# A change to a kernel

A Trainium2 kernel in raw Bass. Each change is traced through the code before it is run; then its result is given, and at the end why.

## The inputs

From the reference program:

~~~python
kernel_name = 'mk_prb_d2_jaxref_r4_d24a75'
~~~

The reference program's inputs, by name, type and shape:

~~~text
L0_attn_x: float32 [2, 2048, 256]
L0_attn_Wq: float32 [256, 256]
L0_attn_bq: float32 [256]
L0_attn_Wk: float32 [256, 256]
L0_attn_bk: float32 [256]
L0_attn_Wv: float32 [256, 256]
L0_attn_bv: float32 [256]
L0_attn_gamma: float32 [256]
L0_attn_beta: float32 [256]
L0_ffn_Wr: float32 [256, 8]
L0_ffn_br: float32 [8]
L0_ffn_W1: float32 [8, 256, 256]
L0_ffn_b1: float32 [8, 256]
L0_ffn_W2: float32 [8, 256, 256]
L0_ffn_b2: float32 [8, 256]
L1_attn_w_qkv: float32 [256, 768]
L1_attn_w_proj: float32 [256, 256]
L1_ffn_router_weight: float32 [16, 256]
L1_ffn_e_bias: float32 [16]
L1_ffn_gate_w: float32 [16, 128, 256]
L1_ffn_up_w: float32 [16, 128, 256]
L1_ffn_down_w: float32 [16, 256, 128]
L1_ffn_sh_gate_w: float32 [256, 256]
L1_ffn_sh_up_w: float32 [256, 256]
L1_ffn_sh_down_w: float32 [256, 256]
~~~

## The kernel

This version passes the check below. Parts that the changes do not touch are left out, as marked.

~~~python
from contextlib import ExitStack
import concourse.bass as bass
from concourse import mybir
P = 128
ALU = mybir.AluOpType
ACT = mybir.ActivationFunctionType
AX = mybir.AxisListType
F32 = mybir.dt.float32
BF16 = mybir.dt.bfloat16
I32 = mybir.dt.int32
U32 = mybir.dt.uint32
class Steps:
    def __init__(self, eng, sem, base=0):
        self.eng, self.sem, self.base, self.n = eng, sem, base, 0
    def __call__(self, ins):
        self.n += 1
        ins.then_inc(self.sem, 1)
        self.eng.wait_ge(self.sem, self.base + self.n)
# ... lines 19 to 24 left out
    def __init__(self, eng, sem, lanes, base=0):
        self.eng, self.sem, self.base, self.n = eng, sem, base, 0
        self.last = [0] * lanes
# ... lines 28 to 31 left out
        self.last[lane] = self.n
# ... lines 33 to 35 left out
def staggered(eng, count, depth, stages, turn=2):
# ... lines 37 to 42 left out
def wait(eng, sem, value):
    if not (isinstance(value, int) and value <= 0):
        eng.wait_ge(sem, value)
def over(ap, n):
    return ap.unsqueeze(2).to_broadcast([ap.shape[0], ap.shape[1], n])
def row_sums(nc, lanes, parts):
    tt = nc.vector.tensor_tensor
# ... lines 50 to 65 left out
    for l, _ in each:
        lanes.join(l)
def square_sums(nc, lanes, parts):
    tt = nc.vector.tensor_tensor
# ... lines 70 to 81 left out
    for l, _, _, _ in each:
        lanes.join(l)
def exact_root(nc, step, a, y, w):
    tt, ts, stt = nc.vector.tensor_tensor, nc.vector.tensor_scalar, nc.vector.scalar_tensor_tensor
# ... lines 86 to 103 left out
def first_weights(nc, w, C, E, ctx):
    K = C // P
    sb = lambda name, shape: ctx.enter_context(nc.sbuf_tensor(name, shape, F32))
# ... lines 107 to 111 left out
    w_in = nc.alloc_semaphore(name="b_w_in")
    def load(eng):
        eng.dma_start(wr[:], w["Wr"].rearrange("(k p) e -> p k e", p=P)).then_inc(w_in, 16)
        eng.dma_start(br[:], w["br"].unsqueeze(0)).then_inc(w_in, 16)
        for dst, name in ((wq, "Wq"), (wk, "Wk"), (wv, "Wv")):
            eng.dma_start(dst[:], w[name].rearrange("(k p) n -> p k n", p=P)).then_inc(w_in, 16)
        for dst, name in ((bq, "bq"), (bk, "bk")):
            eng.dma_start(dst[:], w[name].rearrange("(k p) -> p k", p=P),
                          allow_slow_non_contiguous=True).then_inc(w_in, 16)
        eng.dma_start(bv[:], w["bv"].unsqueeze(0).to_broadcast([P, C])).then_inc(w_in, 16)
    return (wq, wk, wv, bq, bk, bv, wr, br, w_in), load
def norm_and_project(nc, x_dram, xn_dram, mask_dram, kbias_dram, w, shared, load_ahead, qs_dram, ks_dram, vs_dram, ffn_dram, B, T, C, HEADS,
                     HV, ctx):
    sb = lambda name, shape, dt=F32: ctx.enter_context(nc.sbuf_tensor(name, shape, dt))
    ps = lambda name, shape, dt=F32: ctx.enter_context(nc.psum_tensor(name, shape, dt))
    sem = lambda name: nc.alloc_semaphore(name=name)
    K = C // P
    TT = 4
    CH = TT * P
    NT = B * T // P
    HT = NT // B
    N = B * T // CH
    NB = N // B
    D = C // HEADS
    E = w["Wr"].shape[1]
    SLOTS = 2
    NQ = vs_dram.shape[0] // B
    HQ = HEADS // NQ
# ... lines 140 to 145 left out
    q0 = sb("ln_q0", [P, 4, C])
# ... lines 147 to 150 left out
    SUM, NM, VAR, ROOT, REC, NSH, NSL, ZS, MASK = range(9)
# ... lines 152 to 176 left out
    chain, quotient_chain, sum_chain = sem("ln_chain"), sem("ln_quotient"), sem("ln_sum_chain")
# ... lines 178 to 198 left out
    with nc.Block() as block:
        @block.sync
        def _(sp):
# ... lines 202 to 218 left out
            def store(c):
                b, u = divmod(c, NB)
                for i in range(4):
                    sp.wait_ge(parts_ok, c * 4 + (i + 1))
                    dst = (qs_dram, ks_dram)[i // 2]
                    m = i % 2
                    hi, mid, lo = (parts[:, i, p:p + 1, :] for p in range(3))
                    dst = dst[:, :, u * CH:(u + 1) * CH][b * C + m * P:b * C + m * P + P]
                    if i < 2:
                        rows = ((0, 3, parts[:, i]), (3, 2, parts[:, i, 0:2]), (5, 1, hi))
                    else:
                        rows = ((0, 3, hi.to_broadcast([P, 3, CH])), (3, 2, mid.to_broadcast([P, 2, CH])), (5, 1, lo))
# ... lines 231 to 248 left out
            HB = kbias_dram.shape[0] // B
            for b in range(B):
                dst = kbias_dram[b * HB:(b + 1) * HB].rearrange("h (t p) -> t h p", p=P)
                sp.dma_start(dst, kb[b * HT:(b + 1) * HT].unsqueeze(1).to_broadcast([HT, HB, P])).then_inc(stored, 16)
            sp.wait_ge(stored, 16 * (N + 1 + B))
            sp.wait_ge(va_out, 16 * NQ * N)
# ... lines 255 to 259 left out
        def _(pool):
# ... lines 261 to 266 left out
            nc.gpsimd.memset(va[:, :, :, D:D + 1], 1.0).then_inc(va_set, 1)
            def low(t0):
                for t in (t0, t0 + 1):
                    pool.wait_ge(nhi_ok, t + 1)
                    nc.gpsimd.tensor_tensor(lo[:, t % 4, :], q0[:, t % 4, :], hi[:, t % 4, :], ALU.subtract).then_inc(nlo_ok, 1)
            def last_part(c):
                for i in range(4):
                    pool.wait_ge(mid_ok, c * 4 + (i + 1))
                    nc.gpsimd.tensor_tensor(parts[:, i, 2, :], r[:, i, :], parts[:, i, 1, :], ALU.subtract).then_inc(parts_ok, 1)
# ... lines 276 to 284 left out
        def _(pe):
            pe.wait_ge(ident_ok, 1)
            def turn(n):
# ... lines 288 to 357 left out
        def _(act):
# ... lines 359 to 365 left out
            def quotient(t0):
                for t in (t0, t0 + 1):
                    act.wait_ge(root_ok, t // HT + 1)
                    wait(act, xn_ok, t - 3)
                    nc.scalar.activation(q0[:, t % 4, :], c_[:, t, :], ACT.Copy, scale=st[:, REC, t:t + 1]).then_inc(quot_ok, 1)
# ... lines 371 to 374 left out
            def take(c):
# ... lines 376 to 384 left out
            def hidden(c):
                b = c // NB
# ... lines 387 to 394 left out
            def take_values(c):
                if c == 0:
                    act.wait_ge(va_set, 1)
                wait(act, va_out, c * (16 * NQ))
                for i in range(2):
                    act.wait_ge(vb_ok, c * 2 + (i + 1))
                    nc.scalar.activation(va[:, 2 * i:2 * i + 2, :, 0:D], vb[:, i].rearrange("p t (h d) -> p t h d", d=D),
# ... lines 402 to 411 left out
            for c in range(N):
                take(c)
# ... lines 414 to 424 left out
        def _(dve):
            step = Steps(dve, chain)
# ... lines 427 to 437 left out
            def variances(b):
                of = [slice(i * HT // 2, (i + 1) * HT // 2) for i in range(2)]
                square_sums(nc, sums, [(acc[:, q], sq[:, o], st[:, SUM, q]) for q, o in zip(quarters[b], of)])
                ts(st[:, VAR, half[b]], st[:, SUM, half[b]], 1.0 / C, 1e-5, ALU.mult, ALU.add).then_inc(var_ok, 1)
            def roots(b):
# ... lines 443 to 446 left out
                step(nc.vector.reciprocal(st[:, REC, s], st[:, ROOT, s]))
                step(ts(st[:, 9, s], st[:, ROOT, s], 4097.0, None, ALU.mult))
                step(tt(st[:, 10, s], st[:, 9, s], st[:, ROOT, s], ALU.subtract))
                step(tt(st[:, NSH, s], st[:, 10, s], st[:, 9, s], ALU.subtract))
                stt(st[:, NSL, s], st[:, NSH, s], -1.0, st[:, ROOT, s], ALU.mult, ALU.subtract).then_inc(root_ok, 1)
                dve.wait_ge(root_ok, b + 1)
            def quotient(t0):
                pair = [(i, t0 + i, (t0 + i) % 4) for i in range(2)]
                for i, t, b in pair:
                    dve.wait_ge(quot_ok, t + 1)
                    ts(hi[:, b, :].bitcast(I32), q0[:, b, :].bitcast(I32), -4096, None,
# ... lines 458 to 469 left out
                for i, t, b in pair:
                    lanes.join(i)
                    stt(x[:, t, :], pr[:, i, :], st[:, REC, t:t + 1], q0[:, b, :], ALU.mult, ALU.add).then_inc(xn_ok, 1)
# ... lines 473 to 480 left out
            def split(c):
                for i in range(4):
                    dve.wait_ge(hi_ok, c * 4 + (i + 1))
                    wait(dve, parts_ok, (c - 1) * 4 + i + 1 if c else 0)
                    tt(r[:, i, :], qf[:, i, :], parts[:, i, 0, :], ALU.subtract).then_inc(r_ok, 1)
            def biased(c):
                wait(dve, va_ok, c * 2)
                for i in range(2):
                    dve.wait_ge(pv_ok, c * 4 + (i + 1))
                    tt(vb[:, i], pv[:, i], bv[:].unsqueeze(1).to_broadcast([P, 2, C]), ALU.add).then_inc(vb_ok, 1)
            def output(c):
                b = c // NB
                if c % NB == 0:
# ... lines 494 to 498 left out
                for i in range(2):
                    dve.wait_ge(pv_ok, c * 4 + (2 + i + 1))
                    stt(fo[:, c % 2, 2 * i:2 * i + 2, :], pv[:, i], 0.5,
                        b2h[:, b:b + 1, :].to_broadcast([P, 2, C]), ALU.mult, ALU.add).then_inc(fo_ok, 1)
# ... lines 503 to 514 left out
            for c in range(N):
                if c == NB:
# ... lines 517 to 523 left out
                elif c == 1:
                    variances(1)
                elif c == 2:
                    roots(1)
                elif c == N - 2:
                    zero_sums(0)
                elif c == N - 1:
# ... lines 531 to 535 left out
            dve.wait_ge(turned, 1)
            ts(kb[:], pg[0:NT, 0:P], -1.0, 2.0 ** 32, ALU.add, ALU.mult).then_inc(kb_ok, 1)
def attention(nc, qs_dram, ks_dram, vs_dram, kbias_dram, mask_dram, att_dram, slots_dram, B, T, C, HEADS, HV, ctx):
    sb = lambda name, shape, dt=F32: ctx.enter_context(nc.sbuf_tensor(name, shape, dt))
    ps = lambda name, shape, dt=F32: ctx.enter_context(nc.psum_tensor(name, shape, dt))
    sem = lambda name: nc.alloc_semaphore(name=name)
    D = C // HEADS
    HQ = 4
    NQ = B * HEADS // HQ
    QB = 512
    NB = T // QB
    KT = T // P
    R0, R1 = 6 * D + 1, 6 * D + 4
    NEG = -2.0 ** 32
    BF16_ONES = 0x3F803F80
# ... lines 551 to 558 stand in the diff
    for qb in range(NB):
        d = 4 * qb
        for kt in range(d):
            groups.append((qb, [(kt, 0, 512, 0)]))
        groups.append((qb, [(d, 0, 512, 0)]))
        groups.append((qb, [(d + 1, 128, 384, 0), (d + 3, 384, 128, 384)]))
        groups.append((qb, [(d + 2, 256, 256, 0)]))
    NG, N1 = len(groups), len(first)
    ends = [i for i, f in enumerate(first) if f[2] + f[3] == (f[1] + 1) * P]
# ... lines 568 to 602 stand in the diff
    prob = sb("c_prob", [P, NP, HQ, QB])
    osb = sb("c_osb", [P, QB])
    idf = sb("c_idf", [P, P])
    idb = sb("c_idb", [P, P], BF16)
    negk = sb("c_negk", [P, P], BF16)
    cut = sb("c_cut", [P, W1])
    spare = sb("c_spare", [P, 2, W1])
# ... lines 610 to 617 stand in the diff
    pf = ps("c_pf", [P, NF, W1])
# ... lines 619 to 625 stand in the diff
    const_v = sem("c_const_v")
    score_ok = sem("c_score_ok")
    exp_ok = sem("c_exp_ok")
    values_ok = sem("c_values_ok")
    first_ok = sem("c_first_ok")
    max_ok = sem("c_max_ok")
    split_ok = sem("c_split_ok")
    mturn_ok = sem("c_mturn_ok")
    mtake_ok = sem("c_mtake_ok")
    rows_in = sem("c_rows_in")
    take_ok = sem("c_take_ok")
    turn_ok = sem("c_turn_ok")
    att_ok = sem("c_att_ok")
    chain = sem("c_chain")
    chain2 = sem("c_chain2")
    att_out = sem("c_att_out")
    spare_ok = sem("c_spare_ok")
    NZ, XW = 24, slots_dram.shape[1]
    NSLOT = slots_dram.shape[0] // P
    TOP_K = 4
# ... lines 646 to 686 stand in the diff
            nc.gpsimd.memset(idb[:], 0.0)
            nc.gpsimd.memset(cut[:], 0.0)
            nc.gpsimd.memset(negk[:], 0.0).then_inc(const_p, 1)
            pool.wait_ge(const_p, 1)
            for t in (idf, idb):
                nc.gpsimd.affine_select(out=t[:], in_=t[:], compare_op=ALU.not_equal, fill=1.0, base=0,
                                        pattern=[[-1, P]], channel_multiplier=1)
            nc.gpsimd.affine_select(out=cut[:, W1 - P:], in_=cut[:, W1 - P:], compare_op=ALU.is_ge, fill=NEG, base=0,
                                    pattern=[[-1, P]], channel_multiplier=1)
            nc.gpsimd.affine_select(out=negk[:], in_=negk[:], compare_op=ALU.is_ge, fill=NEG, base=0,
                                    pattern=[[1, P]], channel_multiplier=-1).then_inc(const_p, 1)
            pool.wait_ge(const_p, 2)
            nc.gpsimd.memset(ka[6 * D:].rearrange("p a b t -> p (a b t)").bitcast(U32), BF16_ONES).then_inc(const_v, 1)
            pool.wait_ge(const_v, 2)
            nc.gpsimd.memset(zero[:], 0.0).then_inc(zero_ok, 1)
            pool.wait_ge(zero_ok, 1)
            for g in range(NSLOT // NZ):
                if g:
                    pool.wait_ge(filled, 16 * g)
                nc.gpsimd.iota(zero[:].bitcast(I32)[:, :, C:C + 1], pattern=[[P, NZ], [1, 1]], base=B * T * TOP_K + g * NZ * P,
                               channel_multiplier=1).then_inc(zero_ok, 1)
                pool.wait_ge(zero_ok, g + 2)
                pool.dma_start(slots_dram.rearrange("(n p) c -> p n c", p=P)[:, g * NZ:(g + 1) * NZ, :], zero[:]).then_inc(filled, 16)
            for n in range(NQ):
                pool.wait_ge(att_ok, n * NB + NB)
                pool.dma_start(att_dram[:, n:n + 1], att[:, n:n + 1]).then_inc(att_out, 16)
            pool.wait_ge(att_out, 16 * NQ)
            pool.wait_ge(filled, 16 * (NSLOT // NZ))
        @block.tensor
# ... lines 716 to 790 stand in the diff
            nc.vector.memset(mx[:], 0.0).then_inc(const_v, 1)
# ... lines 792 to 844 stand in the diff
    ps = lambda name, shape, dt=F32: ctx.enter_context(nc.psum_tensor(name, shape, dt))
    sem = lambda name: nc.alloc_semaphore(name=name)
    K, TT = C // P, 4
    CH = TT * P
    NCH = T // CH
    NQ = 4
    G = sb("d_gamma", [P, C])
    Bt = sb("d_beta", [P, C])
    ident = sb("d_ident", [P, P])
    chunk_view = lambda t: t[:].rearrange("p a b -> p (a b)").rearrange("p (s t c) -> p s t c", s=2, t=TT)
    x, ff, x1, y1 = (chunk_view(t) for t in spare)
    xn = sb("d_xn", [P, 2, TT, C])
    at = sb("d_at", [P, 2, NQ, TT, C // NQ])
    o = sb("d_o", [P, 2, TT, C])
# ... lines 859 to 861 left out
    NR, E = prob.shape[1], prob.shape[2]
    NP = C // 32
    L = T // M
# ... lines 865 to 879 left out
    chain = [sem(f"d_chain{i}") for i in range(4)]
# ... lines 881 to 885 left out
    turn_ok = sem("d_turn_ok")
    x1_out = [sem(f"d_x1_out{i}") for i in range(2)]
    y1_out = [sem(f"d_y1_out{i}") for i in range(2)]
    N, DEPTH = B * NCH, 6
    place = lambda a, u, s: a.rearrange("(n p) c -> p n c", p=P)[:, bass.ds((u + s * NCH) * TT, TT), :]
    with nc.Block() as block:
        @block.sync
        def _(sp):
            sp.dma_start(G[:], gamma.unsqueeze(0).to_broadcast([P, C])).then_inc(w_in, 16)
            sp.dma_start(Bt[:], beta.unsqueeze(0).to_broadcast([P, C])).then_inc(w_in, 16)
            sp.dma_start(w[:], wqkv.rearrange("(k p) n -> p k n", p=P)).then_inc(wp_in, 16)
            sp.dma_start(rw[:], router_w.rearrange("(k p) e -> p k e", p=P)).then_inc(wp_in, 16)
            def load_attention(n, u, s):
                wait(sp, o_ok, n - 1)
                sp.dma_start(xn[:, s], place(xn_dram, u, s)).then_inc(in_ok[s], 16)
                for q in range(NQ):
                    sp.dma_start(at[:, s, q], att_dram[:, s * NQ + q, bass.ds(u * TT, TT), :]).then_inc(in_ok[s], 16)
# ... lines 903 to 913 left out
        def _(pool):
# ... lines 915 to 919 left out
            def add_beta(n, u, s):
                pool.wait_ge(gm_ok, n + 1)
                nc.gpsimd.tensor_tensor(o[:, s], o[:, s], Bt[:].unsqueeze(1).to_broadcast([P, TT, C]),
# ... lines 923 to 925 left out
        def _(act):
            def root(i):
                def body(n, u, s):
                    act.wait_ge(var_ok[i], n + 1)
                    nc.scalar.activation(rt[:, i, s], va[:, i, s], ACT.Sqrt).then_inc(root_ok[i], 1)
                return body
            def take(n, u, s):
                act.wait_ge(turn_ok, n + 1)
# ... lines 934 to 936 left out
            def take_queries(n, u, s):
                for i in range(2):
                    act.wait_ge(pq_ok, n * 4 + (i + 1))
                    nc.scalar.activation(QT[:, s * K + i, bass.ds(u * CH, CH)], pq[:, i, :], ACT.Copy,
                                         scale=0.25).then_inc(q_ok, 1)
            def take_values(n, u, s):
                for i in range(2):
                    act.wait_ge(pv_ok, n * 2 + (i + 1))
                    dst = V1[:, s, :, bass.ds(u * TT + 2 * i, 2), :].rearrange("p q t e -> p t q e")
                    nc.scalar.copy(dst, pv[:, i].rearrange("p t (q e) -> p t q e", q=NP)).then_inc(v_ok, 1)
# ... lines 947 to 952 left out
            staggered(act, N, DEPTH, [(5, take_queries), (2, root(1)), (0, root(0)), (2, store),
                                      (5, take_values), (4, take), (4, store_normed)])
# ... lines 955 to 958 left out
            nc.scalar.activation(prob[:], pl[:], ACT.Sigmoid).then_inc(prob_ok, 1)
        @block.tensor
        def _(pe):
            pe.wait_ge(id_ok, 1)
            def turn(n, u, s):
# ... lines 964 to 968 left out
                mm.then_inc(turn_ok, 1)
            def products(n, u, s):
# ... lines 971 to 989 left out
                for t in range(TT):
                    for k in range(K):
                        mm = nc.tensor.matmul(pl[:, bass.ds((u + s * NCH) * TT + t, 1), :][:, 0], xs[:, s, k, t * P:(t + 1) * P],
# ... lines 993 to 995 left out
            staggered(pe, N, DEPTH, [(4, turn), (5, products)])
        @block.vector
        def _(dve):
            dve.wait_ge(w_in, 32)
            tt, ts = nc.vector.tensor_tensor, nc.vector.tensor_scalar
            def steps(i, n, per_chunk):
                return Steps(dve, chain[i], n * per_chunk)
            def statistics(step, src, i, s, eps):
# ... lines 1004 to 1009 left out
                tt(diff, me, mo, ALU.subtract)
# ... lines 1011 to 1015 left out
            def normalise(step, src, dst, i, s, n):
# ... lines 1017 to 1036 left out
            def normed_attention(n, u, s):
                normalise(steps(1, n, 5), o[:, s], o[:, s], 0, s, n).then_inc(normed, 1)
                dve.wait_ge(normed, n + 1)
                tt(o[:, s], o[:, s], G[:].unsqueeze(1).to_broadcast([P, TT, C]), ALU.mult).then_inc(gm_ok, 1)
# ... lines 1041 to 1048 left out
            def second_norm(n, u, s):
                wait(dve, turn_ok, n - 1)
                wait(dve, y1_out[s], u * 16)
                normalise(steps(3, n, 5), x1[:, s], y1[:, s], 1, s, n).then_inc(y1_ok, 1)
            def take_products(n, u, s):
                for i in range(4):
# ... lines 1055 to 1057 left out
                    else:
                        dve.wait_ge(pq_ok, n * 4 + (i + 1))
                        src = pq[:, i % 2, :]
                        nc.vector.tensor_copy(KT[:, s * K + i - 2, bass.ds(u * CH, CH)], src).then_inc(k_ok, 1)
                    dst = (QL, KL)[i // 2][:, s * K + i % 2, bass.ds(u * (CH // L), CH // L)]
# ... lines 1063 to 1065 left out
def landmarks(nc, QL, KL, qbd, KS, kb, KTb, Vb, VTb, T, M, D, NPR, ctx):
    sb = lambda name, shape, dt=F32: ctx.enter_context(nc.sbuf_tensor(name, shape, dt))
    ps = lambda name, shape, dt=F32: ctx.enter_context(nc.psum_tensor(name, shape, dt))
    sem = lambda name: nc.alloc_semaphore(name=name)
# ... lines 1070 to 1077 left out
    mx, sm, cm = (sb(f"l_{n}", [P, NPR]) for n in ("mx", "sm", "cm"))
# ... lines 1079 to 1081 left out
    chain, chain_p = sem("l_chain"), sem("l_chain_p")
# ... lines 1083 to 1085 left out
    tt, ts = nc.vector.tensor_tensor, nc.vector.tensor_scalar
    with nc.Block() as block:
        @block.gpsimd
        def _(pool):
# ... lines 1090 to 1094 left out
            nc.gpsimd.affine_select(out=hm[:], in_=hm[:], compare_op=ALU.is_ge, fill=0.0, base=D - 1,
                                    pattern=[[D, H8]], channel_multiplier=-1).then_inc(hm_ok, 1)
# ... lines 1097 to 1122 left out
        def _(act):
            act.wait_ge(d_ok, 1)
            nc.scalar.activation(e2[:], d2[:], ACT.Exp).then_inc(e_ok, 1)
# ... lines 1126 to 1130 left out
        def _(dve):
# ... lines 1132 to 1141 left out
            tt(d2[:], p2[:], over(mx[:], M), ALU.subtract).then_inc(d_ok, 1)
# ... lines 1143 to 1145 left out
            tt(e2[:], e2[:], over(sm[:], M), ALU.mult).then_inc(k2_ok, 1)
# ... lines 1147 to 1156 left out
def kernel3(nc, qbd, KT, V1, tbd, e_bias, comb, rank, picked, GR, TOPG, TOPK, SCALE, T, M, NPR, ctx):
    sb = lambda name, shape, dt=F32: ctx.enter_context(nc.sbuf_tensor(name, shape, dt))
    ps = lambda name, shape, dt=F32: ctx.enter_context(nc.psum_tensor(name, shape, dt))
    sem = lambda name: nc.alloc_semaphore(name=name)
    NT = T // P
    HT = T // 2
# ... lines 1163 to 1184 left out
    NR, E = comb.shape[1], comb.shape[2]
    EG = E // GR
# ... lines 1187 to 1191 left out
    chain, r_in, picked_ok = sem("r_chain"), sem("r_in"), sem("r_picked_ok")
    DEPTH = 4
    with nc.Block() as block:
# ... lines 1195 to 1216 left out
        def _(pe):
# ... lines 1218 to 1228 left out
            def turn(n, bm, r):
# ... lines 1230 to 1237 left out
            def values(n, bm, r):
# ... lines 1239 to 1268 left out
        def _(dve):
# ... lines 1270 to 1272 left out
            groups = sc[:].rearrange("p t (g i) -> p t g i", i=EG)
# ... lines 1274 to 1292 left out
            def count(val, n, items):
                for i0 in items:
                    for after in (True, False):
                        part = []
# ... lines 1297 to 1347 left out
            def divide(n, bm, r):
# ... lines 1349 to 1357 left out
                dst = tbd[:, bass.ds(n, 1), :][:, 0]
# ... lines 1359 to 1365 left out
def inverse(nc, KTb, Vb, VTb, tbd, W, comb, rank, picked, place, share, owner, rows_dram, xrows, slots_dram, early, TOPK, NPR, ITERS,
            ctx):
    sb = lambda name, shape, dt=F32: ctx.enter_context(nc.sbuf_tensor(name, shape, dt))
    ps = lambda name, shape, dt=F32: ctx.enter_context(nc.psum_tensor(name, shape, dt))
    sem = lambda name: nc.alloc_semaphore(name=name)
    NG, M = NPR // 4, VTb.shape[2]
    two = [slice(h * M, (h + 1) * M) for h in range(2)]
    At, X = (sb(f"i_{n}", [P, NPR, M]) for n in ("At", "X"))
# ... lines 1374 to 1376 left out
    NR, E = comb.shape[1], comb.shape[2]
    NT = owner.shape[1]
    C = xrows.shape[2] - 16
    chain = sem("r_chain2")
# ... lines 1381 to 1387 left out
    full, ends, start = (sb(f"r_{n}", [P, E]) for n in ("full", "ends", "start"))
    one_e = sb("r_one_e", [P, E])
    by = sb("r_by", [P, NR, E])
    placef = sb("r_placef", [P, TOPK, NR])
    before = sb("r_before", [1, NT, E])
# ... lines 1393 to 1395 left out
    pm = ps("i_pm", [P, 2 * NG, 4 * P])
# ... lines 1397 to 1399 left out
    rows_in = [sem(f"r_rows_in{i}") for i in range(2)]
    with nc.Block() as block:
# ... lines 1402 to 1443 left out
        def _(pe):
            def iteration(it):
                plan = ((KTb, Vb), (Vb, KTb), (At, X), (At, X), (VTb, B3), (B3, VTb))
# ... lines 1447 to 1474 left out
            for n in range(NPR):
                for h in two:
                    mm = nc.tensor.matmul(pm[h, 0, n * 32:(n + 1) * 32], VTb[h, n, :], tbd[h, n, :], start=True, stop=True,
                                          tile_position=(h.start, h.start))
# ... lines 1479 to 1554 left out
def kernel1(nc, QT, KS, W, wproj, x1_dram, x2_dram, load_ahead, place, xrows, slots_dram, early, B, T, C, M, D, ctx):
    sb = lambda name, shape, dt=F32: ctx.enter_context(nc.sbuf_tensor(name, shape, dt))
    ps = lambda name, shape, dt=F32: ctx.enter_context(nc.psum_tensor(name, shape, dt))
    sem = lambda name: nc.alloc_semaphore(name=name)
# ... lines 1559 to 1561 left out
    NT = T // P
    N, DEPTH = B * NT, 8
# ... lines 1564 to 1571 left out
    mx, sm, rs = (sb(f"k_{n}", [P, 2, H]) for n in ("mx", "sm", "rs"))
# ... lines 1573 to 1578 left out
    po = ps("k_po", [P, 512])
    id0, id_ok, hm_ok, w_in, kbd_ok, chain_p, max_ok, sum_ok = (
# ... lines 1581 to 1587 left out
    at = lambda a, n, u, s: a.rearrange("(n p) c -> n p c", p=P)[bass.ds(u + s * NT, 1)][0]
    with nc.Block() as block:
        @block.sync
        def _(sp):
            sp.dma_start(wp[:], wproj.rearrange("(k p) n -> p k n", p=P)).then_inc(w_in, 16)
            load_ahead(sp)
            def load(n, u, s):
                wait(sp, x2_ok, n - 1)
                sp.dma_start(x1[:, s], at(x1_dram, n, u, s)).then_inc(x_in[s], 16)
# ... lines 1597 to 1628 left out
        def _(pe):
# ... lines 1630 to 1642 left out
            def turn(n, u, s):
# ... lines 1644 to 1648 left out
            def values(n, u, s):
# ... lines 1650 to 1703 left out
def expert_weights(nc, gw, uw, dw, sgw, suw, sdw, C, I, E, NSH, ctx):
    sb = lambda name, shape: ctx.enter_context(nc.sbuf_tensor(name, shape, F32))
    gu = sb("x_gu", [P, C // P, E + NSH, 2 * I])
    d = sb("x_d", [P, E + NSH, C])
    w_in = nc.alloc_semaphore(name="x_w_in")
    def load(eng):
        for e0, n, gs, us, ds in ((0, E, gw, uw, dw), (E, NSH, sgw, suw, sdw)):
            for k in range(C // P):
                eng.dma_start(gu[:, k, e0:e0 + n, 0:I], gs[k * P:(k + 1) * P]).then_inc(w_in, 16)
                eng.dma_start(gu[:, k, e0:e0 + n, I:2 * I], us[k * P:(k + 1) * P]).then_inc(w_in, 16)
            eng.dma_start(d[:, e0:e0 + n, :], ds).then_inc(w_in, 16)
    return gu, d, w_in, load
def experts(nc, turned_dram, gu, d, w_in, share, owner, y4_space, acc_space, slots_dram, parts_dram, x2_dram, out_dram, N, C, I, E, NSH,
            TOPK, ctx):
    sb = lambda name, shape, dt=F32: ctx.enter_context(nc.sbuf_tensor(name, shape, dt))
    sem = lambda name: nc.alloc_semaphore(name=name)
    K, CH, TT = C // P, 512, 4
    NCH, NR = N // CH, N // P
    NS = owner.shape[1]
# ... lines 1723 to 1739 left out
    ps = ctx.enter_context(nc.psum_tensor("x_ps", [P, 8, CH], F32))
    pg = ps[:, 0:4].rearrange("p (s i) n -> p s i n", i=2)
    py = ps[:, 4:8].rearrange("p (s b) (t c) -> p s (b t) c", s=2, c=C)
# ... lines 1743 to 1759 left out
    NQ = NCH * NSH
    with nc.Block() as block:
# ... lines 1762 to 1898 left out
        def _(dve):
# ... lines 1900 to 1926 left out
            def add_residual(c):
# ... lines 1928 to 1931 left out
                for i in range(2):
                    at = slice(2 * i, 2 * i + 2)
# ... lines 1934 to 1950 left out
def two_layers(nc, x, Wq, bq, Wk, bk, Wv, bv, gamma, beta, Wr, br, W1, b1, W2, b2, w_qkv, w_proj, router_wT, e_bias,
               gate_w, up_w, down_w, sh_gate_w, sh_up_w, sh_down_w, out):
    B, T, C = x.shape
    N = B * T
    HEADS, HV = 16, 32
    DA = C // HEADS
    NQ = B * HEADS // 4
# ... lines 1958 to 1960 left out
    I = gate_w.shape[2]
# ... lines 1962 to 1971 left out
    att = dram("s_att", [P, NQ, T // P, 4 * DA])
# ... lines 1973 to 1981 left out
    rows = lambda a: a.rearrange("c s t -> (c s) t")
# ... lines 1983 to 2042 left out
    I = a['L1_ffn_gate_w'].shape[1]
# ... lines 2044 to 2060 left out
~~~

## The check

Each version is built for the chip and then run in the instruction-level simulator with its race detector on. The run must end, and the outputs must be finite and agree with the reference within bounds. A version can fail by a data race, a semaphore race, a deadlock, NaN or inf, wrong values, a read of memory that it has not written, or a refusal by the build. The simulator fills memory that was never written with NaN and refuses most reads of bytes that still belong to an earlier tile.

## Change 1, to the kernel above

~~~diff
--- before.py
+++ after.py
@@ -551,8 +551,8 @@
     W1 = 512
     NF, NS = 3, 3
     first = []
-    for hh in range(HQ):
-        for qt in range(KT):
+    for qt in range(KT):
+        for hh in range(HQ):
             for i, k0 in enumerate(range(0, (qt + 1) * P, W1)):
                 first.append((hh, qt, k0, min(W1, (qt + 1) * P - k0), i))
     groups = []
@@ -568,35 +568,46 @@
     last = [max(g for g in range(NG) if groups[g][0] == qb) for qb in range(NB)]
     LAG, NP = 2, 3
     assert NG % NP == 0
-    FROM, TO = 2, NG - 3
     cost1 = [f[3] + 64 for f in first]
     width = [sum(p[2] for p in g[1]) + 64 for g in groups]
-    def plan(with_first):
-        steps, done, spent, passed = [], 0, 0, 0
-        for g in range(NG):
+    done_at = [max(i for i, f in enumerate(first) if f[1] // 4 == qb) for qb in range(NB)]
+    def lead(s):
+        return min(0.52, 0.21 + 0.6 * s)
+    def plan():
+        steps, done, spent, passed, waiting = [], 0, 0.0, 0.0, []
+        def first_steps(due):
+            nonlocal done, spent
+            while done < NQ * N1 and spent + cost1[done % N1] / sum(cost1) / 2 <= due:
+                m, i = divmod(done, N1)
+                steps.append(("first", m, i, 0))
+                spent += cost1[i] / sum(cost1)
+                done += 1
+                if i in done_at:
+                    steps.append(("max", m, done_at.index(i), 0))
+                    waiting.append((len(steps), m, done_at.index(i)))
+        for j in range(NQ * NG + LAG + 1):
+            n, g = divmod(j, NG)
             for hh in range(HQ):
-                steps.append(("score", g, hh))
-                if with_first and FROM <= g < TO:
-                    passed += width[g]
-                    due = sum(cost1) * passed / (HQ * sum(width[FROM:TO]))
-                    while done < N1 and spent + cost1[done] / 2 <= due:
-                        steps.append(("first", done, 0))
-                        spent += cost1[done]
-                        done += 1
-            if with_first and g == TO:
-                steps.append(("max", 0, 0))
-            if with_first and g == TO + 1:
-                steps.append(("rows", 0, 0))
-            if g >= LAG:
-                steps.append(("values", g - LAG, 0))
-                if g - LAG in last:
-                    steps.append(("take", last.index(g - LAG), 0))
-            if g >= LAG + 1 and g - LAG - 1 in last:
-                steps.append(("turn", last.index(g - LAG - 1), 0))
-        assert done == (N1 if with_first else 0)
-        steps += [("values", g, 0) for g in range(NG - LAG, NG)] + [("take", NB - 1, 0), ("turn", NB - 1, 0)]
+                if n < NQ:
+                    first_steps(passed + lead(passed))
+                if waiting and (len(steps) >= waiting[0][0] + 6 or n == NQ):
+                    _, m, qb = waiting.pop(0)
+                    steps.append(("rows", m, qb, 0))
+                if n < NQ:
+                    steps.append(("score", n, g, hh))
+                    passed += width[g] / sum(width) / HQ
+            if LAG <= j < NQ * NG + LAG:
+                vn, vg = divmod(j - LAG, NG)
+                steps.append(("values", vn, vg, 0))
+                if vg in last:
+                    steps.append(("take", vn, last.index(vg), 0))
+            if j >= LAG + 1:
+                tn, tg = divmod(j - LAG - 1, NG)
+                if tg in last:
+                    steps.append(("turn", tn, last.index(tg), 0))
+        assert done == NQ * N1 and not waiting
         return steps
-    prologue = [("first", i, 0) for i in range(N1)] + [("max", 0, 0), ("rows", 0, 0)]
+    steps = plan()
     qa = sb("c_qa", [P, 2, HQ, T], BF16)
     ka = sb("c_ka", [P, 2, HQ, T], BF16)
     vh = sb("c_vh", [P, 2, KT, HQ, HV])
@@ -610,8 +621,8 @@
     mx = sb("c_mx", [P, HQ, KT, T // W1])
     nm = sb("c_nm", [P, HQ, KT])
     nr = sb("c_nr", [P, HQ, KT])
-    msp = sb("c_msp", [P, HQ, 3, KT], BF16)
-    mT = sb("c_mT", [6 * KT, 2, P], BF16)
+    msp = sb("c_msp", [P, HQ, 3, 4], BF16)
+    mT = sb("c_mT", [12 * HQ, P], BF16)
     maskq = sb("c_maskq", [P, NQ, KT])
     rec = sb("c_rec", [P, 4, HQ])
     att = sb("c_att", [P, NQ, KT, HQ * D])
@@ -619,7 +630,7 @@
     pst = ps("c_pst", [P, NS, QB])
     po = ps("c_po", [P, QB])
     pm = ps("c_pm", [P, QB])
-    qk_in = [sem(f"c_qk_in{h}") for h in range(HQ)]
+    qk_in = [[sem(f"c_qk_in{i}_{h}") for h in range(HQ)] for i in range(2)]
     v_in = [sem(f"c_v_in{i}") for i in range(2)]
     mask_in = sem("c_mask_in")
     const_p = sem("c_const_p")
@@ -646,41 +657,34 @@
     zero = sb("c_zero", [P, NZ, XW])
     zero_ok, filled = sem("c_zero_ok"), sem("c_filled")
     pmb = pm[:].bitcast(BF16)
-    def quads(eng, body):
-        for n in range(NQ):
-            body(n, n % 2, plan(n < NQ - 1), n // 2)
-    def beside(n, steps):
-        return n + 1 if ("max", 0, 0) in steps else n
     with nc.Block() as block:
         @block.sync
         def _(sp):
             def load(m, s):
                 for hh in range(HQ):
                     h = m * HQ + hh
-                    sp.dma_start(qa[0:6 * D, s, hh, :], qs_dram[bass.ds(h * (6 * D), 6 * D)]).then_inc(qk_in[hh], 16)
-                    sp.dma_start(ka[0:6 * D, s, hh, :], ks_dram[bass.ds(h * (6 * D), 6 * D)]).then_inc(qk_in[hh], 16)
+                    sp.dma_start(qa[0:6 * D, s, hh, :], qs_dram[bass.ds(h * (6 * D), 6 * D)]).then_inc(qk_in[s][hh], 16)
+                    sp.dma_start(ka[0:6 * D, s, hh, :], ks_dram[bass.ds(h * (6 * D), 6 * D)]).then_inc(qk_in[s][hh], 16)
                     sp.dma_start(ka[6 * D:6 * D + 1, s, hh, :],
-                                 kbias_dram[bass.ds(m * HQ + hh, 1)]).then_inc(qk_in[hh], 16)
+                                 kbias_dram[bass.ds(m * HQ + hh, 1)]).then_inc(qk_in[s][hh], 16)
                 sp.dma_start(vh[:, s], vs_dram[bass.ds(m, 1)][0]).then_inc(v_in[s], 16)
-            def rows(m, s):
-                sp.wait_ge(mtake_ok, m + 1)
+            def rows(m, qb):
+                sp.wait_ge(mtake_ok, m * NB + qb + 1)
                 for hh in range(HQ):
-                    r = (hh % 2) * 3 * KT
-                    sp.dma_start(qa[R0:R1, s, hh, :].rearrange("c (t n) -> c t n", n=P),
-                                 mT[r:r + 3 * KT, hh // 2, :]).then_inc(rows_in, 16)
+                    sp.dma_start(qa[R0:R1, m % 2, hh, qb * QB:(qb + 1) * QB].rearrange("c (t n) -> c t n", n=P),
+                                 mT[12 * hh:12 * hh + 12, :]).then_inc(rows_in, 16)
             for n in range(NQ):
                 b = n * HQ // HEADS
                 sp.dma_start(maskq[:, n], mask_dram[:, b * KT:(b + 1) * KT]).then_inc(mask_in, 16)
             sp.wait_ge(const_v, 2)
             load(0, 0)
-            rows(0, 0)
-            def body(n, s, steps):
-                if n:
-                    sp.wait_ge(values_ok, n * NG)
-                load(n + 1, 1 - s)
-                rows(n + 1, 1 - s)
-            for n in range(NQ - 1):
-                body(n, n % 2, plan(True))
+            load(1, 1)
+            for kind, n, a, hh in steps:
+                if kind == "rows":
+                    rows(n, a)
+                elif kind == "values" and a == NG - 1 and n + 2 < NQ:
+                    sp.wait_ge(values_ok, (n + 1) * NG)
+                    load(n + 2, n % 2)
         @block.gpsimd
         def _(pool):
             nc.gpsimd.memset(idf[:], 0.0)
@@ -716,75 +720,69 @@
         def _(pe):
             pe.wait_ge(const_p, 2)
             pe.wait_ge(const_v, 2)
-            def first_step(m, s, i):
-                hh, qt, k0, kn, _ = first[i]
-                if qt == 0:
-                    pe.wait_ge(qk_in[hh], m * 48 + 48)
-                wait(pe, max_ok, m * N1 + max(i - (NF - 1), 0))
-                nc.tensor.matmul(pf[:, i % NF, 0:kn], qa[0:R0, s, hh, qt * P:(qt + 1) * P], ka[0:R0, s, hh, k0:k0 + kn],
-                                 start=True, stop=True).then_inc(first_ok, 1)
-            def run(n, m, s, sm, steps, turn):
-                for kind, a, hh in steps:
-                    if kind == "first":
-                        first_step(m, sm, a)
-                    elif kind == "rows":
-                        pe.wait_ge(split_ok, m + 1)
-                        if n is not None:
-                            pe.wait_ge(att_ok, n * NB + (NB - 1))
-                        for i in range(2):
-                            mm = nc.tensor.transpose(pmb[0:6 * KT, i * P:(i + 1) * P],
-                                                     msp[:, 2 * i:2 * i + 2].rearrange("p h c t -> p (h c t)"), idb[:])
-                        mm.then_inc(mturn_ok, 1)
-                    elif kind == "score":
-                        if a == 0 and hh == 0:
-                            pe.wait_ge(rows_in, n * 64 + 64)
-                        qb, pieces = groups[a]
-                        u = a * HQ + hh
-                        wait(pe, exp_ok, n * (NG * HQ) + max(u - (NS - 1), 0))
-                        for kt, q0, qn, at in pieces:
-                            diag = kt >= 4 * qb
-                            mm = nc.tensor.matmul(pst[:, u % NS, at:at + qn], ka[0:R1, s, hh, kt * P:(kt + 1) * P],
-                                                  qa[0:R1, s, hh, qb * QB + q0:qb * QB + q0 + qn],
-                                                  start=True, stop=not diag)
-                            if diag:
-                                mm = nc.tensor.matmul(pst[:, u % NS, at:at + P], idb[:], negk[:], start=False, stop=True)
-                        mm.then_inc(score_ok, 1)
-                    elif kind == "values":
-                        qb, pieces = groups[a]
-                        if a == 0:
-                            pe.wait_ge(v_in[s], turn * 16 + 16)
-                        if a == 0 or groups[a - 1][0] != qb:
-                            wait(pe, take_ok, n * NB + qb)
-                        pe.wait_ge(exp_ok, n * (NG * HQ) + (a + 1) * HQ)
-                        for kt, q0, qn, at in pieces:
-                            for h in range(HQ):
-                                mm = nc.tensor.matmul(po[HV * h:HV * h + HV, q0:q0 + qn], vh[:, s, kt, h, :],
-                                                      prob[:, a % NP, h, at:at + qn], start=(kt == 0),
-                                                      stop=(a in last and kt == pieces[-1][0]),
-                                                      tile_position=(0, HV * h))
-                        mm.then_inc(values_ok, 1)
-                    elif kind == "turn":
-                        pe.wait_ge(take_ok, n * NB + (a + 1))
-                        wait(pe, att_ok, n * NB + a)
-                        pe.wait_ge(mtake_ok, (m if a == NB - 1 else n) + 1)
-                        for t in range(4):
-                            mm = nc.tensor.transpose(pm[:, t * P:(t + 1) * P], osb[:, t * P:(t + 1) * P], idf[:])
-                        mm.then_inc(turn_ok, 1)
-            run(None, 0, 0, 0, prologue, 0)
-            quads(pe, lambda n, s, steps, turn: run(n, beside(n, steps), s, 1 - s, steps, turn))
+            turns = rows = 0
+            for kind, n, a, hh in steps:
+                s = n % 2
+                if kind == "first":
+                    fh, qt, k0, kn, _ = first[a]
+                    i = n * N1 + a
+                    if qt == 0:
+                        pe.wait_ge(qk_in[s][fh], n // 2 * 48 + 48)
+                    wait(pe, max_ok, i - (NF - 1))
+                    nc.tensor.matmul(pf[:, i % NF, 0:kn], qa[0:R0, s, fh, qt * P:(qt + 1) * P], ka[0:R0, s, fh, k0:k0 + kn],
+                                     start=True, stop=True).then_inc(first_ok, 1)
+                elif kind == "rows":
+                    pe.wait_ge(split_ok, n * NB + a + 1)
+                    wait(pe, att_ok, turns)
+                    nc.tensor.transpose(pmb[0:12 * HQ, 0:P], msp[:].rearrange("p h c t -> p (h c t)"), idb[:]).then_inc(mturn_ok, 1)
+                    rows += 1
+                elif kind == "score":
+                    qb, pieces = groups[a]
+                    if hh == 0 and (a == 0 or groups[a - 1][0] != qb):
+                        pe.wait_ge(rows_in, (n * NB + qb + 1) * 64)
+                    u = (n * NG + a) * HQ + hh
+                    wait(pe, exp_ok, u - (NS - 1))
+                    for kt, q0, qn, at in pieces:
+                        diag = kt >= 4 * qb
+                        mm = nc.tensor.matmul(pst[:, u % NS, at:at + qn], ka[0:R1, s, hh, kt * P:(kt + 1) * P],
+                                              qa[0:R1, s, hh, qb * QB + q0:qb * QB + q0 + qn],
+                                              start=True, stop=not diag)
+                        if diag:
+                            mm = nc.tensor.matmul(pst[:, u % NS, at:at + P], idb[:], negk[:], start=False, stop=True)
+                    mm.then_inc(score_ok, 1)
+                elif kind == "values":
+                    qb, pieces = groups[a]
+                    if a == 0:
+                        pe.wait_ge(v_in[s], n // 2 * 16 + 16)
+                    if a == 0 or groups[a - 1][0] != qb:
+                        wait(pe, take_ok, n * NB + qb)
+                    pe.wait_ge(exp_ok, (n * NG + a + 1) * HQ)
+                    for kt, q0, qn, at in pieces:
+                        for h in range(HQ):
+                            mm = nc.tensor.matmul(po[HV * h:HV * h + HV, q0:q0 + qn], vh[:, s, kt, h, :],
+                                                  prob[:, a % NP, h, at:at + qn], start=(kt == 0),
+                                                  stop=(a in last and kt == pieces[-1][0]),
+                                                  tile_position=(0, HV * h))
+                    mm.then_inc(values_ok, 1)
+                elif kind == "turn":
+                    pe.wait_ge(take_ok, n * NB + (a + 1))
+                    wait(pe, att_ok, turns)
+                    wait(pe, mtake_ok, rows)
+                    for t in range(4):
+                        mm = nc.tensor.transpose(pm[:, t * P:(t + 1) * P], osb[:, t * P:(t + 1) * P], idf[:])
+                    mm.then_inc(turn_ok, 1)
+                    turns += 1
         @block.scalar
         def _(act):
-            def body(n, s, steps, turn):
-                for kind, g, hh in steps:
-                    if kind != "score":
-                        continue
-                    u = g * HQ + hh
-                    w = sum(p[2] for p in groups[g][1])
-                    act.wait_ge(score_ok, n * (NG * HQ) + (u + 1))
-                    if hh == 0:
-                        wait(act, values_ok, n * NG + g - (NP - 1))
-                    nc.scalar.activation(prob[:, g % NP, hh, 0:w], pst[:, u % NS, 0:w], ACT.Exp).then_inc(exp_ok, 1)
-            quads(act, body)
+            for kind, n, g, hh in steps:
+                if kind != "score":
+                    continue
+                u = (n * NG + g) * HQ + hh
+                w = sum(p[2] for p in groups[g][1])
+                act.wait_ge(score_ok, u + 1)
+                if hh == 0:
+                    wait(act, values_ok, n * NG + g - (NP - 1))
+                nc.scalar.activation(prob[:, g % NP, hh, 0:w], pst[:, u % NS, 0:w], ACT.Exp).then_inc(exp_ok, 1)
         @block.vector
         def _(dve):
             nc.vector.memset(qa[6 * D:].rearrange("p a b t -> p (a b t)").bitcast(U32), BF16_ONES)
@@ -792,53 +790,47 @@
             dve.wait_ge(mask_in, 16 * NQ)
             dve.wait_ge(const_v, 2)
             tt = nc.vector.tensor_tensor
-            def mask_of(n):
-                return maskq[:, n] if isinstance(n, int) else maskq[:, bass.ds(n, 1)][:, 0]
-            def run(n, m, s, steps):
-                for kind, a, hh in steps:
-                    if kind == "first":
-                        fh, qt, k0, kn, part = first[a]
-                        dve.wait_ge(first_ok, m * N1 + (a + 1))
-                        if k0 + kn == (qt + 1) * P:
-                            j = ends.index(a)
-                            if j >= 2:
-                                dve.wait_ge(max_ok, m * N1 + ends[j - 2] + 1)
-                            nc.vector.tensor_tensor_reduce(spare[:, j % 2, 0:kn], pf[:, a % NF, 0:kn], cut[:, W1 - kn:], 1.0, 0.0,
-                                                           ALU.add, ALU.max, mx[:, fh, qt, part:part + 1]).then_inc(max_ok, 1)
-                        else:
-                            nc.vector.tensor_reduce(mx[:, fh, qt, part:part + 1], pf[:, a % NF, 0:kn], AX.X,
-                                                    ALU.max).then_inc(max_ok, 1)
-                    elif kind == "max":
-                        dve.wait_ge(max_ok, m * N1 + N1)
-                        step = Steps(dve, chain, m * 5)
-                        step(nc.vector.tensor_reduce(nm[:], mx[:], AX.X, ALU.max))
-                        step(nc.vector.tensor_scalar(nm[:], nm[:], 0.0, -1.0, ALU.max, ALU.mult))
-                        step(nc.vector.tensor_copy(msp[:, :, 0, :], nm[:]))
-                        step(tt(nr[:], nm[:], msp[:, :, 0, :], ALU.subtract))
-                        step(nc.vector.tensor_copy(msp[:, :, 1, :], nr[:]))
-                        tt(msp[:, :, 2, :], nr[:], msp[:, :, 1, :], ALU.subtract).then_inc(split_ok, 1)
-                    elif kind == "rows":
-                        dve.wait_ge(mturn_ok, m + 1)
-                        wait(dve, rows_in, m * 64)
-                        nc.vector.tensor_copy(mT[:], pmb[0:6 * KT, 0:2 * P].rearrange("p (i n) -> p i n", i=2)).then_inc(mtake_ok, 1)
-                    elif kind == "take":
-                        dve.wait_ge(values_ok, n * NG + (last[a] + 1))
-                        wait(dve, turn_ok, n * NB + a)
-                        nc.vector.tensor_copy(osb[:], po[:]).then_inc(take_ok, 1)
-                    elif kind == "turn":
-                        dve.wait_ge(turn_ok, n * NB + (a + 1))
-                        step = Steps(dve, chain2, n * (3 * NB) + 3 * a)
-                        o = pm[:].rearrange("p (t h e) -> p t h e", t=4, h=HQ)
-                        step(nc.vector.tensor_scalar(rec[:], o[:, :, :, D], 1e-30, None, ALU.max))
-                        step(nc.vector.reciprocal(rec[:], rec[:]))
-                        qm = mask_of(n)[:, a * 4:a * 4 + 4]
-                        step(tt(rec[:], rec[:], over(qm, HQ), ALU.mult))
-                        dst = att[:, bass.ds(n, 1)] if not isinstance(n, int) else att[:, n:n + 1]
-                        dst = dst[:, 0, a * 4:a * 4 + 4, :].rearrange("p t (h d) -> p t h d", d=D)
-                        tt(dst, o[:, :, :, 0:D], rec[:].unsqueeze(3).to_broadcast([P, 4, HQ, D]),
-                           ALU.mult).then_inc(att_ok, 1)
-            run(None, 0, 0, prologue)
-            quads(dve, lambda n, s, steps, turn: run(n, beside(n, steps), s, steps))
+            for kind, n, a, hh in steps:
+                if kind == "first":
+                    fh, qt, k0, kn, part = first[a]
+                    i = n * N1 + a
+                    dve.wait_ge(first_ok, i + 1)
+                    if k0 + kn == (qt + 1) * P:
+                        j = n * len(ends) + ends.index(a)
+                        if j >= 2:
+                            dve.wait_ge(max_ok, (j - 2) // len(ends) * N1 + ends[(j - 2) % len(ends)] + 1)
+                        nc.vector.tensor_tensor_reduce(spare[:, j % 2, 0:kn], pf[:, i % NF, 0:kn], cut[:, W1 - kn:], 1.0, 0.0,
+                                                       ALU.add, ALU.max, mx[:, fh, qt, part:part + 1]).then_inc(max_ok, 1)
+                    else:
+                        nc.vector.tensor_reduce(mx[:, fh, qt, part:part + 1], pf[:, i % NF, 0:kn], AX.X,
+                                                ALU.max).then_inc(max_ok, 1)
+                elif kind == "max":
+                    dve.wait_ge(max_ok, n * N1 + done_at[a] + 1)
+                    step = Steps(dve, chain, (n * NB + a) * 5)
+                    of = slice(4 * a, 4 * a + 4)
+                    step(nc.vector.tensor_reduce(nm[:, :, of], mx[:, :, of, :], AX.X, ALU.max))
+                    step(nc.vector.tensor_scalar(nm[:, :, of], nm[:, :, of], 0.0, -1.0, ALU.max, ALU.mult))
+                    step(nc.vector.tensor_copy(msp[:, :, 0, :], nm[:, :, of]))
+                    step(tt(nr[:, :, of], nm[:, :, of], msp[:, :, 0, :], ALU.subtract))
+                    step(nc.vector.tensor_copy(msp[:, :, 1, :], nr[:, :, of]))
+                    tt(msp[:, :, 2, :], nr[:, :, of], msp[:, :, 1, :], ALU.subtract).then_inc(split_ok, 1)
+                elif kind == "rows":
+                    dve.wait_ge(mturn_ok, n * NB + a + 1)
+                    wait(dve, rows_in, (n * NB + a) * 64)
+                    nc.vector.tensor_copy(mT[:], pmb[0:12 * HQ, 0:P]).then_inc(mtake_ok, 1)
+                elif kind == "take":
+                    dve.wait_ge(values_ok, n * NG + (last[a] + 1))
+                    wait(dve, turn_ok, n * NB + a)
+                    nc.vector.tensor_copy(osb[:], po[:]).then_inc(take_ok, 1)
+                elif kind == "turn":
+                    dve.wait_ge(turn_ok, n * NB + (a + 1))
+                    step = Steps(dve, chain2, n * (3 * NB) + 3 * a)
+                    o = pm[:].rearrange("p (t h e) -> p t h e", t=4, h=HQ)
+                    step(nc.vector.tensor_scalar(rec[:], o[:, :, :, D], 1e-30, None, ALU.max))
+                    step(nc.vector.reciprocal(rec[:], rec[:]))
+                    step(tt(rec[:], rec[:], over(maskq[:, n, a * 4:a * 4 + 4], HQ), ALU.mult))
+                    dst = att[:, n, a * 4:a * 4 + 4, :].rearrange("p t (h d) -> p t h d", d=D)
+                    tt(dst, o[:, :, :, 0:D], rec[:].unsqueeze(3).to_broadcast([P, 4, HQ, D]), ALU.mult).then_inc(att_ok, 1)
 def join_and_project(nc, x_dram, xn_dram, att_dram, ffn_dram, gamma, beta, x1_dram, rows_dram, turned_dram, wqkv, router_w, QT, KT,
                      V1, QL, KL, prob, spare, B, T, C, M, ctx):
     sb = lambda name, shape, dt=F32: ctx.enter_context(nc.sbuf_tensor(name, shape, dt))
~~~

### Trace

1. The diff, in order.
- `first` becomes qt-major instead of head-major.
- `plan()` builds one list for all quads, with `lead`, `done_at` and `waiting`; `prologue` and `quads` go.
- `msp` becomes [P,HQ,3,4] and `mT` becomes [12*HQ,P].
- `qk_in` becomes two sets of four semaphores.
- The SP queue loads quads 0 and 1 up front, sends rows per (quad, qb), and loads n+2 after the values of n.
- PE, ACT and DVE walk `steps` with global counters. The buffers touched include `pf`, `pst`, `po`, `pm`, `mx`, `nm`, `nr`, `msp`, `mT`, `qa` and `ka`.

2. Sizes. The old `mT` had 6*KT partitions. The other phases use C=256, two batches and 16 heads, so D=16, HQ=4, NQ=8, R0=97, R1=100. Taking T=2048 gives KT=16 and NB=4. Groups per qb number 4qb+3, so NG=36, which meets `NG % NP == 0`. Firsts per head are 4·(1+2+3+4)=40, so N1=160, and `ends` has 64 entries. PSUM is 3+3+1+1 = 8 banks, unchanged. `mT` and `msp` shrink.

3. Can a score be listed before its rows? PE waits `rows_in, (n * NB + qb + 1) * 64`, and no assertion covers this. Costs per head are 1536, 3840, 6144 and 8448, giving cumulative fractions 0.077, 0.269, 0.577 and 1. Widths are 1472, 3776, 6080 and 8384, so the scores of qb 1, 2, 3 begin at 0.075, 0.266 and 0.575. At passed=0, due is 0.21: the qb 0 firsts, its max and about 18 more firsts are appended, so `len(steps)` is beyond +6 and rows(0,0) precedes score 0. The qb 1 firsts end where 1.6p+0.21 reaches 0.269, near p=0.04. A score adds about 0.007 and brings about two firsts, so six steps pass in two or three scores, before 0.075. For qb 2, p is about 0.23 against 0.266. For qb 3 it is 0.495 against 0.575. For quad 1, qb 0, p is about 0.56 against 1. Later quads have the full 0.52 lead, so each block finishes still earlier. Rows always precede their scores.

4. Does the plan drain? Due reaches 8 at passed 7.48, so `done == NQ * N1` holds. The last j is NQ*NG+LAG: values end at j-1 and the last turn is listed at j. `n < NQ` stops firsts and scores.

5. `msp` has one copy. Can a max overwrite it before the transpose? Consecutive maxes are at least 16 firsts apart, since qb 0 has 4·4 of them, while rows are popped at the first hh trip after six steps. After the initial burst each trip adds only a few firsts, and the burst stops at 0.21, below the second max at 0.269. So DVE meets rows k first, whose `wait_ge(mturn_ok, n * NB + a + 1)` follows the PE read. Only then does it run max k+1.

6. Two row transposes without a turn between: can the second overwrite `pm` while DVE copies the first? PE waits `split_ok, n * NB + a + 1`, raised by the last DVE operation of max k+1, which stands behind the copy of rows k. The Trainium skill states that the VectorE queue is strict FIFO and that the next op does not start until the pipe empties, so that increment follows the copy. Between turns and rows, `att_ok, turns` and `mtake_ok, rows` cover both directions, because DVE walks the same list.

7. `mT` reuse: DVE waits `rows_in, (n * NB + a) * 64` before the copy, so all four DMAs of the previous block have completed. SP sends block k only after `mtake_ok` k+1, so increments of two blocks never mix in one wait. The layout is row 12hh+4c+t. The destination is [3,4,128] over c and t, and the source has 12 rows in that same c, t order; the old code paired [3,16,128] with 48 rows likewise.

8. `pf`: i=n*160+a. PE waits `max_ok` i-2, meaning instruction i-3 is complete, the one in slot i%3. For i=160 the slot is 1, as for 157, and the wait is 158. DVE waits `first_ok` i+1. For `spare`, j=64 uses slot 0 and waits for end 62 of quad 0: (62//64)*160+ends[62]+1. This is right, and 64 is even.

9. `max` reads `mx[:, :, of, :]` after `max_ok` n*160+done_at+1; with qt-major order all heads of that qb are in. Unused parts of `mx` keep the memset zero, and the result is clamped at 0 anyway. The next quad overwrites these columns only after the first `Steps` wait. The chain uses five increments per block with base (n*4+a)*5, which is consistent. For RAW on nm, nr and msp on DVE, every producer that a later operation of the chain reads has a step wait.

10. Loads. Loads 0 and 1 are in flight together. Would one semaphore per head be ambiguous? The separate sets close this: `qk_in[s]` waits n//2*48+48, each being the full sum of three DMAs, and `v_in[s]` waits n//2*16+16. Load n+2 waits `values_ok` (n+1)*36, which PE reaches after all firsts, scores and values of quad n. Firsts of n+2 begin near passed n+1.48, and that values step sits near n+1.06, so PE does not block SP's wait.

11. Rows now land in `qa[R0:R1]` while firsts read `qa[0:R0]` of that slot: partitions 97–99 against 0–96, disjoint. Scores of qb read columns 512qb onwards, while the DMA for qb+1 writes the next 512. Quad n-2's scores in that slot precede load n. Both slots were preset with ones behind `const_v`.

12. ACT and PE: exp of group j waits values through j-3, issued one iteration before the scores of j. The score slot u%3 waits `exp_ok` u-2. `po` reuse waits `take_ok` n*4+qb, and `osb` reuse waits `turn_ok` n*4+a with the prior turn earlier in the list. Every wait points backwards in one common list, SP included, so no cycle forms.

13. Build matters. The mask and `dst` slices use plain integers and have the same shapes. The transpose output is bf16 [48,128], even and aligned. Four more semaphores are allocated; the total is not formable because many allocations are left out.

14. Forecast. No fault was found. The riskiest new access is the single `msp`/`pm` path shared by successive blocks; `mturn_ok` before the next max and `split_ok` before the next transpose close it. The unseen semaphore total is the small residue. A pass is expected.

Verdict before the run: it passes the check (chance of passing: 87 in 100).

### Result

The version passed the check. It also gave the right result on a Trainium2 chip.

## Why change 1 passed

A near version failed with a semaphore race:

~~~text
SemaphoreRace: SP (I-2986) increments semaphore 150:c_qk_in0 from 48 to 64 and is not ordered after PE (I-3313)'s wait for it >= 48, which can be met by SP (I-2973) (incremented it to 16), SP (I-2974) (incremented it to 32), SP (I-2975) (incremented it to 48) and also by SP (I-2974) (incremented it to 32), SP (I-2975) (incremented it to 48) and this update: on hardware the wait may pass after either.
~~~

From that version to this one:

~~~diff
--- before.py
+++ after.py
@@ -631,5 +631,5 @@
     po = ps("c_po", [P, QB])
     pm = ps("c_pm", [P, QB])
-    qk_in = [sem(f"c_qk_in{h}") for h in range(HQ)]
+    qk_in = [[sem(f"c_qk_in{i}_{h}") for h in range(HQ)] for i in range(2)]
     v_in = [sem(f"c_v_in{i}") for i in range(2)]
     mask_in = sem("c_mask_in")
@@ -664,8 +664,8 @@
                 for hh in range(HQ):
                     h = m * HQ + hh
-                    sp.dma_start(qa[0:6 * D, s, hh, :], qs_dram[bass.ds(h * (6 * D), 6 * D)]).then_inc(qk_in[hh], 16)
-                    sp.dma_start(ka[0:6 * D, s, hh, :], ks_dram[bass.ds(h * (6 * D), 6 * D)]).then_inc(qk_in[hh], 16)
+                    sp.dma_start(qa[0:6 * D, s, hh, :], qs_dram[bass.ds(h * (6 * D), 6 * D)]).then_inc(qk_in[s][hh], 16)
+                    sp.dma_start(ka[0:6 * D, s, hh, :], ks_dram[bass.ds(h * (6 * D), 6 * D)]).then_inc(qk_in[s][hh], 16)
                     sp.dma_start(ka[6 * D:6 * D + 1, s, hh, :],
-                                 kbias_dram[bass.ds(m * HQ + hh, 1)]).then_inc(qk_in[hh], 16)
+                                 kbias_dram[bass.ds(m * HQ + hh, 1)]).then_inc(qk_in[s][hh], 16)
                 sp.dma_start(vh[:, s], vs_dram[bass.ds(m, 1)][0]).then_inc(v_in[s], 16)
             def rows(m, qb):
@@ -728,5 +728,5 @@
                     i = n * N1 + a
                     if qt == 0:
-                        pe.wait_ge(qk_in[fh], n * 48 + 48)
+                        pe.wait_ge(qk_in[s][fh], n // 2 * 48 + 48)
                     wait(pe, max_ok, i - (NF - 1))
                     nc.tensor.matmul(pf[:, i % NF, 0:kn], qa[0:R0, s, fh, qt * P:(qt + 1) * P], ka[0:R0, s, fh, k0:k0 + kn],
~~~

The easiest place to break is the load count. The change issues `load(0, 0)` and `load(1, 1)` back to back, so two quads' DMAs are in flight before PE has waited for either.

The near version kept one semaphore per head. The message shows the result on `c_qk_in0`. PE's wait for 48 can be met by 16, 32 and 48 from quad 0's three DMAs. It can also be met by I-2974, I-2975 and the increment from 48 to 64, I-2986. `load(0, 0)` issues thirteen DMAs and its first is I-2973, so I-2986 is the first DMA of `load(1, 1)`. Then the transfer of I-2973 may not have landed. The message says that on hardware the wait may pass after either set. The Trainium skill's DMA page gives the hardware reason: two DMAs in flight on one semaphore can fill each other's count.

Here `qk_in` has a set per slot, and PE waits `pe.wait_ge(qk_in[s][fh], n // 2 * 48 + 48)`. Quad 0 alone feeds set 0 up to 48. The next load on a set stands behind `sp.wait_ge(values_ok, (n + 1) * NG)`. PE reaches that count only after its waits for quad n, so each wait needs exactly the three DMAs of its own load.

The earlier passing kernel shared the semaphores safely: `load(n + 1, 1 - s)` came after `rows`, whose `mtake_ok` wait followed PE's first products of the quad before.

The trace in hindsight. The forecast was right. Step 10 decided it: it asked about one semaphore per head, then closed it with the separate sets and the `values_ok` gate, which is the real risk.

Step 3 is false in "about 18 more firsts". The total cost is 79872, and 0.21 of it is 16773. The 16 firsts of qb 0 cost 6144, and 24 more fit under the half-cost rule; its conclusion stands.

Step 6 is false in "the next op does not start until the pipe empties": the skill's VectorE page says a next op that is not held starts earlier, and that DRAIN is no visibility fence. The five `Steps` waits ahead of the `split_ok` operation are the firmer support.

Step 2 took T=2048 and C=256 from the list of inputs, outside the printed lines of the kernel. The result settles step 13's doubt over the semaphore total.

To carry over. When a change issues the loads of both buffer slots before the first is consumed, and the consumer waits for the first load alone, check that each slot has its own DMA semaphore, or that the second load is ordered after the increments of the first, and that the next load on a semaphore is ordered after the consumer's wait on the previous one or after the increments which that wait counted.
